# A change to a kernel

A Trainium2 kernel in raw Bass. Each change is traced through the code before it is run; then its result is given, and at the end why.

## The inputs

The reference program's inputs, by name, type and shape:

~~~text
L0_attn_x: float32 [4, 2048, 512]
L0_attn_ln_g: float32 [512]
L0_attn_ln_b: float32 [512]
L0_attn_W_qkv: float32 [512, 1536]
L0_attn_b_qkv: float32 [1536]
L0_attn_W_gate: float32 [512, 512]
L0_attn_b_gate: float32 [512]
L0_attn_W_proj: float32 [512, 512]
L0_attn_b_proj: float32 [512]
L0_ffn_U1: float32 [512, 128]
L0_ffn_V1: float32 [128, 2048]
L0_ffn_b1: float32 [2048]
L0_ffn_U2: float32 [2048, 128]
L0_ffn_V2: float32 [128, 512]
L0_ffn_b2: float32 [512]
~~~

## The kernel

This version passes the check below. Parts that the changes do not touch are left out, as marked.

~~~python
import concourse.bass as bass
from concourse import mybir
from contextlib import ExitStack
F32 = mybir.dt.float32
F32R = mybir.dt.float32r
ALU = mybir.AluOpType
ACT = mybir.ActivationFunctionType
AX = mybir.AxisListType
P = 128
BATCHES = 4
SEQ = 2048
DM = 512
HEAD = 32
DFF = 2048
RANK = 128
KT = DM // P
HPG = P // HEAD
FT = DFF // P
PAIRS = FT // 2
CHUNKS = BATCHES * SEQ // P
POSITIONS = SEQ // P
GROUP = 2 * P
GROUPS = CHUNKS // 2
EPS = 1e-5
NH = DM // HEAD
class Chunk:
    def __init__(self, p, off):
        self.p, self.off = p, off
        self.slot = off % 4
        self.half = off % 2
        m = 4 * p + off if isinstance(p, int) else None
        self.exists = m is None or 0 <= m < CHUNKS
        self.first = m is not None and m < BATCHES
        self.row = (p + off // 4) * P
    def done(self, per=1, i=1):
        return self.p * (4 * per) + (per * self.off + i)
    def dmas(self):
        return self.p * 16 + 16 * (self.off // 4 + 1)
class Group:
    def __init__(self, p, off):
        self.p, self.off = p, off
        g = 2 * p + off if isinstance(p, int) else None
        self.exists = g is None or 0 <= g < GROUPS
    def done(self, per=1, i=1):
        return self.p * (2 * per) + (per * self.off + i)
    def chunk(self, a):
        return Chunk(self.p, 2 * self.off + a)
def wait(eng, sem, value):
    if isinstance(value, int) and value <= 0:
        return
    eng.wait_ge(sem, value)
def is_last(p):
    return isinstance(p, int) and p == POSITIONS
def steps(step):
    for p in range(POSITIONS + 1):
        for b in range(BATCHES):
            step(p, b)
def block_kernel(nc, x, ln_g, ln_b, w_qkv, b_qkv, w_gate, b_gate, w_proj, b_proj,
                 u1, v1, b1, u2, v2, b2, x_turned, out, carry_dram, rows_dram):
    ctx = ExitStack()
    with ctx:
        def sb(name, shape, dt=F32):
            return ctx.enter_context(nc.sbuf_tensor(name, shape, dt))
        def sb_over(name, over, shape, dt):
            with nc.sbuf_tensor(name, shape, F32) as first:
                pass
            return first, sb(over, shape, dt)
        def sem(name):
            return ctx.enter_context(nc.semaphore(name))
# ... lines 70 to 75 left out
        GATE, KEY, QUERY, VALUE = range(4)
        bias = sb("bias", [P, 4, DM])
# ... lines 78 to 85 left out
        xs = sb("xs", [P, 4, DM])
        xt = sb("xt", [P, 2, KT, P])
        rows = sb("rows", [P, 2, P])
        x1s = sb("x1s", [P, 4, DM])
        zs = sb("zs", [P, DM])
        gate = sb("gate", [P, DM])
        keys = sb("keys", [P, 2, DM])
        values = sb("values", [P, 2, DM])
        queries = sb("queries", [P, DM])
# ... lines 95 to 97 left out
        stats, small = sb("stats", [P, 4, 6]), sb("small", [P, 4, 8])
# ... lines 99 to 102 left out
        zt_hi, zt_lo = sb("zt_hi", [P, KT, P], F32R), sb("zt_lo", [P, KT, P], F32R)
        query_t, key_t = sb("query_t", [P, KT, P]), sb("key_t", [P, KT, P])
        ot_hi, ot_lo = sb("ot_hi", [P, KT, P], F32R), sb("ot_lo", [P, KT, P], F32R)
        state_bd = sb("state_bd", [P, 4, KT, P])
        probs = sb("probs", [P, HPG, KT * P])
# ... lines 108 to 111 left out
        h_full, h_lo = sb_over("h_full", "h_lo", [P, 2, 2 * GROUP], F32R)
        lnb_wide = probs[:, 0, :].rearrange("p (k n) -> p k n", k=KT)
        def bank(name):
            return ctx.enter_context(nc.psum_tensor(name, [P, DM], F32))
        ps_a = bank("ps_a")
        ps_b = bank("ps_b")
        ps_t = bank("ps_t")
        ps_c = bank("ps_c")
        ps_d = bank("ps_d")
        ps_h = [bank("ps_h0"), bank("ps_h1")]
        ps_q = bank("ps_q")
        ps_scores = [ps_c, ps_d, ps_t, ps_a]
        names = """vectors_turned cols_ready stage_hi stage_lo stage_bias consts_pool state_zero
            biases late_biases vectors wide bias_ready
            x_stats x_small z_ready xb_ready zt_hi_ready zt_ready
            gate_done gate_evac gate_sig gate_scale_ready
            key_done key_steps key_ready key_hi_ready key_lo_ready
            query_done query_steps value_done value_ready
# ... lines 130 to 136 left out
        xt_in = [sem(f"xt_in{i}") for i in range(4)]
        rows_out = [sem(f"rows_out{i}") for i in range(4)]
        rows_in = [sem(f"rows_in{i}") for i in range(4)]
        stored = [sem(f"stored{i}") for i in range(4)]
        carry_out = [sem(f"carry_out{i}") for i in range(4)]
        stage_in = [sem(f"stage_in{i}") for i in range(6)]
        wq_v = w_qkv.rearrange("(k p) n -> k p n", p=P)
        wg_v = w_gate.rearrange("(k p) n -> k p n", p=P)
        tiles = [(wg_v[k, :, :], wx_hi[:, k, GATE, :], wx_lo[:, k, GATE, :], None, None) for k in range(KT)]
        for group, third in ((KEY, 1), (QUERY, 0), (VALUE, 2)):
# ... lines 147 to 150 left out
        flat = "p k n -> p (k n)"
# ... lines 152 to 162 left out
        FIRST = 4 * KT
        early_tiles = range(FIRST, FIRST + 3)
        late_tiles = [range(FIRST + 3, FIRST + 9), range(FIRST + 9, FIRST + 12), range(FIRST + 12, len(tiles))]
        def stage(t):
            i = t % 6
            return x1s[:, i, :] if i < 4 else h_full[:, i - 4, :]
        with_bias = [t for t, tile in enumerate(tiles) if tile[4] is not None]
        bias_order = [KEY, QUERY, VALUE]
        bias_banks = [ps_c, ps_d, ps_h[0]]
        block = ctx.enter_context(nc.Block())
        @block.sync
        def _(sp):
            def load_x(c):
                if not c.exists:
                    return
                wait(sp, s["x1_steps"], Chunk(c.p, c.off - 4).done(3, 1))
                sp.dma_start(xs[:, c.slot, :], x[c.slot, bass.ds(c.row, P), :]).then_inc(x_in[c.slot], 16)
                wait(sp, s["zt_ready"], Chunk(c.p, c.off - 2).done())
                sp.dma_start(xt[:, c.half, :, :].rearrange(flat), x_turned[c.slot, c.row // P, :, :])\
                    .then_inc(xt_in[c.slot], 16)
            def turn_rows(c):
                if not c.exists:
                    return
                sp.wait_ge(s["x_stats"], c.done(2, 2))
                sp.dma_start(rows_dram[c.slot, :].rearrange("(t a) -> t a", a=1), small[:, c.slot, 2:3]).then_inc(rows_out[c.slot], 16)
                sp.wait_ge(rows_out[c.slot], c.dmas())
                wait(sp, s["z_ready"], Chunk(c.p, c.off - 2).done())
                sp.dma_start(rows[:, c.half, :],
                             rows_dram[c.slot, :].rearrange("(a t) -> a t", a=1).broadcast_to([P, P]))\
                    .then_inc(rows_in[c.slot], 16)
            def store(c):
                sp.wait_ge(s["result_ready"], c.done())
                sp.dma_start(out[c.slot, bass.ds(c.row, P), :], x1s[:, c.slot, :]).then_inc(stored[c.slot], 16)
            at = 0
            for v, k in ((b1, FT), (ln_g, KT), (ln_b, KT)):
# ... lines 198 to 200 left out
            def load_tiles(ts):
                for t in ts:
                    src, slot = tiles[t][0], stage(t)
                    if t >= 6:
                        sp.wait_ge(s["stage_lo"], t - 5)
                        used = sum(w <= t - 6 for w in with_bias)
                        if used:
                            sp.wait_ge(s["stage_bias"], used)
                    dst = slot if len(src.shape) == 2 else slot.rearrange("p (k n) -> p k n", k=src.shape[1])
                    sp.dma_start(dst, src).then_inc(stage_in[t % 6], 16)
            load_x(Chunk(0, 0))
            load_tiles(range(6))
            turn_rows(Chunk(0, 0))
            load_tiles(range(6, 8))
            load_x(Chunk(0, 1))
            load_tiles(range(8, FIRST))
            load_x(Chunk(0, 2))
            load_tiles(range(FIRST, FIRST + 6))
            def step(p, b):
                turn_rows(Chunk(p, b + 1))
                if isinstance(p, int) and 4 * p + b < 2:
                    load_tiles((range(FIRST + 6, FIRST + 9), range(FIRST + 9, len(tiles)))[b])
                if b % 2:
                    g = Group(p, (b - 5) // 2)
                    for a in range(2):
                        if g.exists:
                            store(g.chunk(a))
                c = Chunk(p, b)
                if c.exists:
                    sp.wait_ge(s["den_steps"], c.done(6, 2))
                    sp.dma_start(carry_dram[c.slot:c.slot + 1, :], key_sums[P - 1:P, :])\
                        .then_inc(carry_out[c.slot], 16)
                after = Chunk(p, b + 1)
                if after.exists and not after.first:
                    sp.wait_ge(carry_out[c.slot], c.dmas())
                    sp.dma_start(key_sums[:, :], carry_dram[after.slot:after.slot + 1, :].broadcast_to([P, DM]))\
                        .then_inc(s["carry_in"], 16)
                load_x(Chunk(p, b + 3))
# ... lines 239 to 243 left out
        def _(pool):
            E = nc.gpsimd
# ... lines 246 to 259 left out
            def tiny(out_, a, b, op, sem_):
                E.tensor_tensor(out_, a, b, op).then_inc(sem_, 1)
            def small_stats(c):
                if not c.exists:
                    return
                var, r, done = small[:, c.slot, 3:4], small[:, c.slot, :], s["x_small"]
                pool.wait_ge(s["x_stats"], c.done(2, 2))
                wait(pool, s["value_ready"], Chunk(c.p, c.off - 4).done())
                tiny(r[:, 0:1], var, eps_col[:, :], ALU.add, done)
                pool.wait_ge(done, c.done(5, 1))
                tiny(r[:, 1:2], r[:, 0:1], minus_half[:, :], ALU.pow, done)
                tiny(r[:, 5:6], r[:, 0:1], eps_col[:, :], ALU.mult, done)
                pool.wait_ge(done, c.done(5, 3))
                tiny(r[:, 6:7], r[:, 5:6], var, ALU.add, done)
                pool.wait_ge(done, c.done(5, 4))
                tiny(r[:, 4:5], r[:, 6:7], minus_half[:, :], ALU.pow, done)
            def center(c):
                if not c.exists:
                    return
                mine = xt[:, c.half, :, :]
                pool.wait_ge(xt_in[c.slot], c.dmas())
                pool.wait_ge(rows_in[c.slot], c.dmas())
                E.tensor_tensor(mine, mine, rows[:, c.half, :].unsqueeze(1).broadcast_to([P, KT, P]),
                                ALU.subtract).then_inc(s["z_ready"], 1)
            def add_bias(c):
                if c.exists:
                    pool.wait_ge(s["x_stats"], c.done(2, 1))
                    E.tensor_tensor(xs[:, c.slot, :], xs[:, c.slot, :], bias_proj[:, :], ALU.add)\
                        .then_inc(s["xb_ready"], 1)
            pool.wait_ge(s["consts_pool"], 7)
            small_stats(Chunk(0, 0))
            center(Chunk(0, 0))
            small_stats(Chunk(0, 1))
            pool.wait_ge(s["late_biases"], 16 * 2)
            add_bias(Chunk(0, 0))
            def h_tail(g, i):
                pool.wait_ge(s["h_hi_ready"], g.done(PAIRS, i + 1))
                E.tensor_tensor(h_lo[:, i % 2, :], h_full[:, i % 2, :], h_hi[:, i % 2, :].bitcast(F32),
                                ALU.subtract).then_inc(s["h_lo_ready"], 1)
            def step(p, b):
                n, c, d = Chunk(p, b), Chunk(p, b - 1), Chunk(p, b - 2)
                ffn = Group(p, (b - 3) // 2) if b % 2 else Group(p, (b - 4) // 2)
                pairs = range(4) if b % 2 else range(4, 8)
                if d.exists:
                    pool.wait_ge(s["z1_ready"], d.done())
                    E.tensor_tensor(x1s[:, d.slot, :], x1s[:, d.slot, :], bias_out[:, :], ALU.add)\
                        .then_inc(s["x1b_ready"], 1)
                if b % 2 == 0:
                    center(Chunk(p, b + 1))
                    add_bias(Chunk(p, b + 1))
                if ffn.exists and b % 2 == 0 and not is_last(p):
                    h_tail(ffn, pairs[0])
                if n.exists:
                    eps_wide = eps_col[:, :].broadcast_to([P, DM])
                    pool.wait_ge(s["key_steps"], n.done(3, 3))
                    E.tensor_tensor(keys[:, n.half, :], keys[:, n.half, :], eps_wide, ALU.add)\
                        .then_inc(s["key_ready"], 1)
                if b % 2:
                    center(Chunk(p, b + 1))
                    add_bias(Chunk(p, b + 1))
                if ffn.exists and not is_last(p):
                    if b % 2:
                        h_tail(ffn, pairs[0])
                    h_tail(ffn, pairs[1])
                if n.exists:
                    pool.wait_ge(s["key_hi_ready"], n.done())
                    E.tensor_tensor(key_lo[:, :], keys[:, n.half, :], key_hi[:, :].bitcast(F32),
                                    ALU.subtract).then_inc(s["key_lo_ready"], 1)
                if ffn.exists and not is_last(p):
                    h_tail(ffn, pairs[2])
                    h_tail(ffn, pairs[3])
                if c.exists:
                    pool.wait_ge(s["x1_steps"], c.done(3, 3))
                    wait(pool, s["z1_ready"], d.done())
                    tiny(small1[:, 0:1], moments1[:, 1:2], eps_col[:, :], ALU.add, s["x1_small"])
                    pool.wait_ge(s["x1_small"], c.done(2, 1))
                    tiny(small1[:, 1:2], small1[:, 0:1], minus_half[:, :], ALU.pow, s["x1_small"])
                small_stats(Chunk(p, b + 2))
            steps(step)
        @block.scalar
        def _(act):
            E = nc.scalar
            act.dma_start(bias[:, GATE, :], b_gate.rearrange("(a n) -> a n", a=1).broadcast_to([P, DM]))\
                .then_inc(s["biases"], 16)
            act.wait_ge(s["vectors_turned"], 1)
            E.activation(cols[:, :], ps_q[:, 0:FT + 2 * KT], ACT.Copy).then_inc(s["cols_ready"], 1)
            act.wait_ge(s["cols_ready"], 1)
            def z_head(c):
                if c.exists:
                    act.wait_ge(s["z_ready"], c.done())
                    before = Chunk(c.p, c.off - 1)
                    if before.exists:
                        act.wait_ge(s["value_done"], before.done())
                    E.activation(zt_hi[:, :, :].rearrange(flat), xt[:, c.half, :, :].rearrange(flat), ACT.Copy)\
                        .then_inc(s["zt_hi_ready"], 1)
            def tile_heads(ts):
                for t in ts:
                    _, hi, _, k, _ = tiles[t]
                    act.wait_ge(stage_in[t % 6], 16 * (t // 6 + 1))
                    scale = 1.0 if k is None else g_cols[:, k:k + 1]
                    E.activation(hi, stage(t), ACT.Copy, scale=scale).then_inc(s["stage_hi"], 1)
            tile_heads(range(6))
            b_row = b_qkv.rearrange("(a n) -> a n", a=1)
            for group, third in ((KEY, 1), (QUERY, 0), (VALUE, 2)):
                act.dma_start(bias[:, group, :], b_row[:, third * DM:(third + 1) * DM].broadcast_to([P, DM]))\
                    .then_inc(s["biases"], 16)
            tile_heads(range(6, 8))
            z_head(Chunk(0, 0))
            tile_heads(range(8, FIRST))
            act.dma_start(bias_proj[:, :], b_proj.rearrange("(a n) -> a n", a=1).broadcast_to([P, DM]))\
                .then_inc(s["late_biases"], 16)
            act.dma_start(bias_out[:, :], b2.rearrange("(a n) -> a n", a=1).broadcast_to([P, DM]))\
                .then_inc(s["late_biases"], 16)
            def gelu(g, i):
                act.wait_ge(s["h_done"], g.done(PAIRS, i + 1))
                for a in range(2):
                    last = E.activation(h_full[:, i % 2, a * GROUP:(a + 1) * GROUP],
                                        ps_h[i % 2][:, a * GROUP:(a + 1) * GROUP], ACT.Gelu_apprx_tanh,
                                        bias=b1_cols[:, 2 * i + a:2 * i + a + 1])
                last.then_inc(s["h_full_ready"], 1)
            def step(p, b):
                n, c, d = Chunk(p, b), Chunk(p, b - 1), Chunk(p, b - 2)
                ffn = Group(p, (b - 3) // 2) if b % 2 else Group(p, (b - 4) // 2)
                pairs = range(4) if b % 2 else range(4, 8)
                if c.exists:
                    act.wait_ge(s["tq_done"], c.done())
                    E.activation(query_t[:, :, :].rearrange(flat), ps_t[:, :], ACT.Copy)\
                        .then_inc(s["query_t_ready"], 1)
                if n.exists:
                    act.wait_ge(s["gate_evac"], n.done())
                    E.activation(gate[:, :], gate[:, :], ACT.Sigmoid, accum_out=gate_sum[:, :])\
                        .then_inc(s["gate_sig"], 1)
                if isinstance(p, int) and 4 * p + b == 0:
                    tile_heads(early_tiles)
                if d.exists:
                    act.wait_ge(s["tx_done"], d.done())
                    E.activation(x1t_hi[:, :, d.half * P:(d.half + 1) * P],
                                 ps_t[:, :].rearrange("p (k n) -> p k n", k=KT), ACT.Copy)\
                        .then_inc(s["x1t_hi_ready"], 1)
                if c.exists:
                    act.wait_ge(s["tk_done"], c.done())
                    E.activation(key_t[:, :, :].rearrange(flat), ps_t[:, :], ACT.Copy)\
                        .then_inc(s["key_t_ready"], 1)
                if b % 2 and ffn.exists:
                    act.wait_ge(s["p_done"], ffn.done())
                    E.activation(pt_hi[:, :], ps_c[:, 0:GROUP], ACT.Copy).then_inc(s["pt_hi_ready"], 1)
                if ffn.exists and b % 2 == 0:
                    gelu(ffn, pairs[0])
                if ffn.exists and b % 2:
                    gelu(ffn, pairs[0])
                if ffn.exists:
                    gelu(ffn, pairs[1])
                if n.exists:
                    act.wait_ge(s["key_ready"], n.done())
                    E.activation(key_hi[:, :], keys[:, n.half, :], ACT.Copy).then_inc(s["key_hi_ready"], 1)
                if ffn.exists:
                    gelu(ffn, pairs[2])
                if c.exists:
                    act.wait_ge(s["ot_done"], c.done())
                    E.activation(ot_hi[:, :, :].rearrange(flat), ps_b[:, :], ACT.Copy)\
                        .then_inc(s["ot_hi_ready"], 1)
                z_head(Chunk(p, b + 1))
                if ffn.exists:
                    gelu(ffn, pairs[3])
                    if b % 2 == 0:
                        act.wait_ge(s["qacc_done"], ffn.done())
                        E.activation(qt_hi[:, :], ps_q[:, 0:GROUP], ACT.Copy).then_inc(s["qt_hi_ready"], 1)
                if isinstance(p, int) and 4 * p + b < 3:
                    tile_heads(late_tiles[b])
            steps(step)
        @block.vector
        def _(dve):
            E = nc.vector
            def x_stats_wait(c):
                if c.exists:
                    dve.wait_ge(x_in[c.slot], c.dmas())
                    before = Chunk(c.p, c.off - 4)
                    wait(dve, s["x_small"], before.done(5, 5))
                    if before.exists:
                        dve.wait_ge(rows_out[c.slot], before.dmas())
            def x_stats(c):
                if c.exists:
                    E.bn_stats(stats[:, c.slot, :], xs[:, c.slot, :]).then_inc(s["x_stats"], 1)
            def x_moments(c):
                if c.exists:
                    E.bn_aggr(small[:, c.slot, 2:4], stats[:, c.slot, :]).then_inc(s["x_stats"], 1)
            E.memset(state_bd[:, :, :, :].rearrange("p b k n -> p (b k n)"), 0.0).then_inc(s["state_zero"], 1)
            def first_stats(m):
                x_stats_wait(Chunk(0, m))
                x_stats(Chunk(0, m))
                dve.wait_ge(s["x_stats"], 2 * m + 1)
                x_moments(Chunk(0, m))
            first_stats(0)
            dve.wait_ge(s["cols_ready"], 1)
            def z_tail(c):
                if c.exists:
                    dve.wait_ge(s["zt_hi_ready"], c.done())
                    E.tensor_tensor(zt_lo[:, :, :].rearrange(flat), xt[:, c.half, :, :].rearrange(flat),
                                    zt_hi[:, :, :].rearrange(flat).bitcast(F32), ALU.subtract)\
                        .then_inc(s["zt_ready"], 1)
            def tile_tails(ts):
                for t in ts:
                    _, hi, lo, k, _ = tiles[t]
                    dve.wait_ge(s["stage_hi"], t + 1)
                    if k is None:
                        E.tensor_tensor(lo, stage(t), hi.bitcast(F32), ALU.subtract)\
                            .then_inc(s["stage_lo"], 1)
                    else:
                        E.scalar_tensor_tensor(out=lo, in0=stage(t), scalar=g_cols[:, k:k + 1],
                                               in1=hi.bitcast(F32), op0=ALU.mult, op1=ALU.subtract)\
                            .then_inc(s["stage_lo"], 1)
            tile_tails(range(8))
            z_tail(Chunk(0, 0))
            tile_tails(range(8, 10))
            first_stats(1)
            tile_tails(range(10, FIRST))
            dve.wait_ge(s["biases"], 16 * 4)
            for i, group in enumerate(bias_order):
                dve.wait_ge(s["stage_bias"], KT * (i + 1))
                ps = bias_banks[i]
                E.tensor_tensor(bias[:, group, :], ps[:, :], bias[:, group, :], ALU.add)\
                    .then_inc(s["bias_ready"], 1)
            dve.wait_ge(s["bias_ready"], 3)
            def squared_relu(n, done, chain, ps, group, dst, between=lambda: None):
                dve.wait_ge(done, n.done())
                E.scalar_tensor_tensor(out=dst, in0=ps[:, :], scalar=small[:, n.slot, 4:5],
                                       in1=bias[:, group, :], op0=ALU.mult, op1=ALU.add).then_inc(chain, 1)
                dve.wait_ge(chain, n.done(3, 1))
                E.scalar_tensor_tensor(out=dst, in0=dst, scalar=gate_scale[:, 1:2], in1=gate[:, :],
                                       op0=ALU.mult, op1=ALU.mult).then_inc(chain, 1)
                between()
                dve.wait_ge(chain, n.done(3, 2))
                E.scalar_tensor_tensor(out=dst, in0=dst, scalar=0.0, in1=dst, op0=ALU.max, op1=ALU.mult)\
                    .then_inc(chain, 1)
            def h_head(g, i, tail=False):
                dve.wait_ge(s["h_full_ready"], g.done(PAIRS, i + 1))
                E.tensor_copy(h_hi[:, i % 2, :], h_full[:, i % 2, :]).then_inc(s["h_hi_ready"], 1)
                if tail:
                    dve.wait_ge(s["h_hi_ready"], g.done(PAIRS, i + 1))
                    dve.wait_ge(s["h_lo_ready"], g.done(PAIRS, i))
                    E.tensor_tensor(h_lo[:, i % 2, :], h_full[:, i % 2, :], h_hi[:, i % 2, :].bitcast(F32),
                                    ALU.subtract).then_inc(s["h_lo_ready"], 1)
            def step(p, b):
# ... lines 503 to 506 left out
                def x1t_tail():
                    if d.exists:
                        dve.wait_ge(s["x1t_hi_ready"], d.done())
                        part = slice(d.half * P, (d.half + 1) * P)
                        E.tensor_tensor(x1t_lo[:, :, part], ps_t[:, :].rearrange("p (k n) -> p k n", k=KT),
                                        x1t_hi[:, :, part].bitcast(F32), ALU.subtract).then_inc(s["x1t_ready"], 1)
                if n.exists:
                    dve.wait_ge(s["gate_done"], n.done())
                    dve.wait_ge(s["x_small"], n.done(5, 2))
                    E.scalar_tensor_tensor(out=gate[:, :], in0=ps_b[:, :], scalar=small[:, n.slot, 1:2],
                                           in1=bias[:, GATE, :], op0=ALU.mult, op1=ALU.add)\
                        .then_inc(s["gate_evac"], 1)
# ... lines 519 to 522 left out
                    E.reciprocal(gate_scale[:, 1:2], gate_scale[:, 0:1]).then_inc(s["gate_scale_ready"], 1)
                    dve.wait_ge(s["gate_scale_ready"], n.done(2, 2))
                    dve.wait_ge(s["x_small"], n.done(5, 5))
                    squared_relu(n, s["key_done"], s["key_steps"], ps_a, KEY, keys[:, n.half, :],
                                 x1t_tail)
                else:
                    x1t_tail()
# ... lines 530 to 539 left out
                if n.exists:
                    if c.exists:
                        dve.wait_ge(s["tq_done"], c.done())
                    squared_relu(n, s["query_done"], s["query_steps"], ps_b, QUERY, queries[:, :])
                if b % 2 and ffn.exists:
                    dve.wait_ge(s["pt_hi_ready"], ffn.done())
                    E.tensor_tensor(pt_lo[:, :], ps_c[:, 0:GROUP], pt_hi[:, :].bitcast(F32), ALU.subtract)\
                        .then_inc(s["pt_ready"], 1)
                if ffn.exists and b % 2 == 0:
                    h_head(ffn, pairs[0], finishing)
                if n.exists:
                    dve.wait_ge(s["value_done"], n.done())
                    E.scalar_tensor_tensor(out=values[:, n.half, :], in0=ps_a[:, :],
                                           scalar=small[:, n.slot, 4:5], in1=bias[:, VALUE, :],
                                           op0=ALU.mult, op1=ALU.add).then_inc(s["value_ready"], 1)
                if isinstance(p, int) and 4 * p + b == 0:
                    tile_tails(early_tiles)
# ... lines 557 to 579 left out
                        .then_inc(s["ot_ready"], 1)
                elif ffn.exists:
                    h_head(ffn, pairs[2], finishing)
                z_tail(Chunk(p, b + 1))
                if ffn.exists:
                    h_head(ffn, pairs[3], finishing)
                if n.exists:
                    den_steps = s["den_steps"]
                    dve.wait_ge(s["sums_done"], n.done())
                    if c.exists:
                        dve.wait_ge(carry_out[c.slot], c.dmas())
                    if n.first:
                        E.tensor_copy(key_sums[:, :], ps_b[:, :]).then_inc(den_steps, 1)
                    else:
                        dve.wait_ge(s["carry_in"], Chunk(n.p, n.off - 4).done(16, 16))
                        E.tensor_tensor(key_sums[:, :], ps_b[:, :], key_sums[:, :], ALU.add).then_inc(den_steps, 1)
                    dve.wait_ge(den_steps, n.done(6, 1))
                    dve.wait_ge(s["query_steps"], n.done(3, 3))
                    E.scalar_tensor_tensor(out=gate[:, :], in0=queries[:, :], scalar=EPS, in1=key_sums[:, :],
                                           op0=ALU.add, op1=ALU.mult).then_inc(den_steps, 1)
                    dve.wait_ge(den_steps, n.done(6, 2))
                    E.tensor_reduce(den[:, 0, :], gate[:, :].rearrange("p (h d) -> p h d", d=HEAD), AX.X,
# ... lines 602 to 645 left out
        def _(pe):
            E = nc.tensor
            def product(ps, weights, moving, start=True, stop=True):
                last = len(weights) - 1
                for i, ((wh, wl), (mh, ml)) in enumerate(zip(weights, moving)):
                    E.matmul(ps, wh, mh, start=start and i == 0, stop=False)
                    E.matmul(ps, wh, ml, start=False, stop=False)
                    mm = E.matmul(ps, wl, mh, start=False, stop=stop and i == last)
                return mm
            def transpose4(src, done):
                for k in range(KT):
                    mm = E.transpose(ps_t[:, k * P:(k + 1) * P], src[:, k * P:(k + 1) * P], ident[:, :])
                mm.then_inc(done, 1)
            def project(group, ps, done):
                product(ps[:, :], [(zt_hi[:, k, :], zt_lo[:, k, :]) for k in range(KT)],
                        [(wx_hi[:, k, group, :], wx_lo[:, k, group, :]) for k in range(KT)]).then_inc(done, 1)
            pe.wait_ge(s["vectors"], 48)
            pe.wait_ge(s["consts_pool"], 7)
            rows = FT + 2 * KT
            E.transpose(ps_q[:, 0:rows], vector_rows, ident[0:rows, 0:rows]).then_inc(s["vectors_turned"], 1)
            def bias_products(i):
                if i == 0:
                    pe.wait_ge(s["wide"], KT)
                for t in with_bias[KT * i:KT * (i + 1)]:
                    k = tiles[t][3]
                    pe.wait_ge(stage_in[t % 6], 16 * (t // 6 + 1))
                    E.matmul(bias_banks[i][:, :], lnb_wide[:, k, :], stage(t), start=k == 0, stop=k == KT - 1)\
                        .then_inc(s["stage_bias"], 1)
            bias_products(0)
            def h_pair(g, i):
                if i == 0:
                    pe.wait_ge(s["pt_ready"], g.done())
                if i >= 2:
                    pe.wait_ge(s["h_full_ready"], g.done(PAIRS, i - 1))
                else:
                    wait(pe, s["h_full_ready"], Group(g.p, g.off - 1).done(PAIRS, PAIRS - 1 + i))
                for a in range(2):
                    j = 2 * i + a
                    mm = product(ps_h[i % 2][:, a * GROUP:(a + 1) * GROUP], [(v1_hi[:, j, :], v1_lo[:, j, :])],
                                 [(pt_hi[:, :], pt_lo[:, :])])
                mm.then_inc(s["h_done"], 1)
            def q_pair(g, i):
                pe.wait_ge(s["h_lo_ready"], g.done(PAIRS, i + 1))
                if i == 0:
                    wait(pe, s["qt_ready"], Group(g.p, g.off - 1).done())
                cols = [slice(a * GROUP, (a + 1) * GROUP) for a in range(2)]
                mm = product(ps_q[:, 0:GROUP], [(u2_hi[:, 2 * i + a, :], u2_lo[:, 2 * i + a, :]) for a in range(2)],
                             [(h_hi[:, i % 2, q], h_lo[:, i % 2, q]) for q in cols],
                             start=i == 0, stop=i == PAIRS - 1)
                if i == PAIRS - 1:
                    mm.then_inc(s["qacc_done"], 1)
            def step(p, b):
# ... lines 698 to 701 left out
                if n.exists:
                    pe.wait_ge(s["zt_ready"], n.done())
                    if c.exists:
                        pe.wait_ge(s["den_steps"], c.done(6, 1))
                    else:
                        bias_products(1)
                        pe.wait_ge(s["stage_lo"], KT)
                    project(GATE, ps_b, s["gate_done"])
                    if not c.exists:
                        bias_products(2)
                        pe.wait_ge(s["stage_lo"], 2 * KT)
                if c.exists:
                    pe.wait_ge(s["den_steps"], c.done(6, 6))
                    if d.exists:
                        pe.wait_ge(s["probs_ready"], d.done(HPG, HPG))
                    transpose4(queries, s["tq_done"])
                if n.exists:
                    if d.exists:
                        pe.wait_ge(s["x1_steps"], d.done(3, 1))
                    project(KEY, ps_a, s["key_done"])
                    if not c.exists:
                        pe.wait_ge(s["stage_lo"], FIRST)
                if d.exists:
                    pe.wait_ge(s["z1_ready"], d.done())
                    if c.exists:
                        pe.wait_ge(s["query_t_ready"], c.done())
                    else:
                        pe.wait_ge(s["probs_ready"], d.done(HPG, HPG))
                    transpose4(zs, s["tx_done"])
                if result is not None and result.exists:
# ... lines 732 to 752 left out
                if b % 2 and ffn.exists:
                    if isinstance(p, int) and p == 0:
                        pe.wait_ge(s["stage_lo"], len(tiles))
                    pe.wait_ge(s["x1t_ready"], d.done())
                    pe.wait_ge(s["state_ready"], d.done())
# ... lines 758 to 761 left out
                if ffn.exists and b % 2 == 0:
                    h_pair(ffn, pairs[0])
                if n.exists:
                    pe.wait_ge(s["key_steps"], n.done(3, 1))
                    project(VALUE, ps_a, s["value_done"])
                if ffn.exists and b % 2:
                    h_pair(ffn, pairs[0])
                if ffn.exists:
                    h_pair(ffn, pairs[1])
                if c.exists:
# ... lines 772 to 775 left out
                    if not c.first:
                        pe.wait_ge(s["state_ready"], Chunk(c.p, c.off - 4).done())
                    if not c.first:
                        for ft in range(KT):
# ... lines 780 to 849 left out
_INS = ['L0_attn_x', 'L0_attn_ln_g', 'L0_attn_ln_b', 'L0_attn_W_qkv', 'L0_attn_b_qkv', 'L0_attn_W_gate',
        'L0_attn_b_gate', 'L0_attn_W_proj', 'L0_attn_b_proj', 'L0_ffn_U1', 'L0_ffn_V1', 'L0_ffn_b1',
        'L0_ffn_U2', 'L0_ffn_V2', 'L0_ffn_b2']
def kernel(**inputs):
# ... lines 854 to 859 left out
    for name in _INS:
        a = _np.ascontiguousarray(inputs[name])
        arrays[name] = a
        args.append(nc.dram_tensor(name, a.shape, _mybir.dt.from_np(a.dtype), kind="ExternalInput").ap())
    x = arrays["L0_attn_x"].reshape(BATCHES, POSITIONS, P, KT, P)
    arrays["x_turned"] = _np.ascontiguousarray(x.transpose(0, 1, 4, 3, 2)).reshape(BATCHES, POSITIONS, P, DM)
    args.append(nc.dram_tensor("x_turned", (BATCHES, POSITIONS, P, DM), _mybir.dt.float32, kind="ExternalInput").ap())
    out = nc.dram_tensor("out", (BATCHES, SEQ, DM), _mybir.dt.float32, kind="ExternalOutput").ap()
    carry_dram = nc.dram_tensor("carry_rows", (BATCHES, DM), _mybir.dt.float32, kind="Internal").ap()
    rows_dram = nc.dram_tensor("turned_rows", (BATCHES, P), _mybir.dt.float32, kind="Internal").ap()
# ... lines 870 to 873 left out
~~~

## The check

Each version is built for the chip and then run in the instruction-level simulator with its race detector on. The run must end, and the outputs must be finite and agree with the reference within bounds. A version can fail by a data race, a semaphore race, a deadlock, NaN or inf, wrong values, a read of memory that it has not written, or a refusal by the build. The simulator fills memory that was never written with NaN and refuses most reads of bytes that still belong to an earlier tile.

## Change 1, to the kernel above

~~~diff
--- before.py
+++ after.py
@@ -36,6 +36,8 @@
         return self.p * (4 * per) + (per * self.off + i)
     def dmas(self):
         return self.p * 16 + 16 * (self.off // 4 + 1)
+    def turned(self):
+        return self.dmas() - (16 if self.slot == 0 else 0)
 class Group:
     def __init__(self, p, off):
         self.p, self.off = p, off
@@ -121,9 +123,9 @@
         ps_h = [bank("ps_h0"), bank("ps_h1")]
         ps_q = bank("ps_q")
         ps_scores = [ps_c, ps_d, ps_t, ps_a]
-        names = """vectors_turned cols_ready stage_hi stage_lo stage_bias consts_pool state_zero
+        names = """gate_bias vectors_turned cols_ready stage_hi stage_lo stage_bias consts_pool state_zero
             biases late_biases vectors wide bias_ready
-            x_stats x_small z_ready xb_ready zt_hi_ready zt_ready
+            x_stats x_small z_ready xb_ready tz_done zt_hi_ready zt_ready
             gate_done gate_evac gate_sig gate_scale_ready
             key_done key_steps key_ready key_hi_ready key_lo_ready
             query_done query_steps value_done value_ready
@@ -139,7 +141,7 @@
         rows_in = [sem(f"rows_in{i}") for i in range(4)]
         stored = [sem(f"stored{i}") for i in range(4)]
         carry_out = [sem(f"carry_out{i}") for i in range(4)]
-        stage_in = [sem(f"stage_in{i}") for i in range(6)]
+        stage_in = [sem(f"stage_in{i}") for i in range(4 * KT)]
         wq_v = w_qkv.rearrange("(k p) n -> k p n", p=P)
         wg_v = w_gate.rearrange("(k p) n -> k p n", p=P)
         tiles = [(wg_v[k, :, :], wx_hi[:, k, GATE, :], wx_lo[:, k, GATE, :], None, None) for k in range(KT)]
@@ -163,9 +165,17 @@
         FIRST = 4 * KT
         early_tiles = range(FIRST, FIRST + 3)
         late_tiles = [range(FIRST + 3, FIRST + 9), range(FIRST + 9, FIRST + 12), range(FIRST + 12, len(tiles))]
+        RING = 6
+        stages = [x1s[:, i, :] for i in range(4)] + [h_full[:, i, :] for i in range(2)]
+        stages += [keys[:, i, :] for i in range(2)] + [queries[:, :]]
+        stages += [probs[:, i, :] for i in range(1, HPG)] + [values[:, i, :] for i in range(2)]
+        stages += [t_[:, :, :].rearrange(flat) for t_ in (query_t, key_t)]
+        def stage_of(t):
+            return t if t < FIRST else t % RING
         def stage(t):
-            i = t % 6
-            return x1s[:, i, :] if i < 4 else h_full[:, i - 4, :]
+            return stages[stage_of(t)]
+        def tile_landed(eng, t):
+            eng.wait_ge(stage_in[stage_of(t)], 16 if t < FIRST else 16 * ((t - FIRST) // RING + 2))
         with_bias = [t for t, tile in enumerate(tiles) if tile[4] is not None]
         bias_order = [KEY, QUERY, VALUE]
         bias_banks = [ps_c, ps_d, ps_h[0]]
@@ -178,6 +188,9 @@
                 wait(sp, s["x1_steps"], Chunk(c.p, c.off - 4).done(3, 1))
                 sp.dma_start(xs[:, c.slot, :], x[c.slot, bass.ds(c.row, P), :]).then_inc(x_in[c.slot], 16)
                 wait(sp, s["zt_ready"], Chunk(c.p, c.off - 2).done())
+                if c.p or c.off:
+                    load_turned(c)
+            def load_turned(c):
                 sp.dma_start(xt[:, c.half, :, :].rearrange(flat), x_turned[c.slot, c.row // P, :, :])\
                     .then_inc(xt_in[c.slot], 16)
             def turn_rows(c):
@@ -185,7 +198,7 @@
                     return
                 sp.wait_ge(s["x_stats"], c.done(2, 2))
                 sp.dma_start(rows_dram[c.slot, :].rearrange("(t a) -> t a", a=1), small[:, c.slot, 2:3]).then_inc(rows_out[c.slot], 16)
-                sp.wait_ge(rows_out[c.slot], c.dmas())
+                sp.wait_ge(rows_out[c.slot], c.turned())
                 wait(sp, s["z_ready"], Chunk(c.p, c.off - 2).done())
                 sp.dma_start(rows[:, c.half, :],
                              rows_dram[c.slot, :].rearrange("(a t) -> a t", a=1).broadcast_to([P, P]))\
@@ -201,19 +214,18 @@
             def load_tiles(ts):
                 for t in ts:
                     src, slot = tiles[t][0], stage(t)
-                    if t >= 6:
-                        sp.wait_ge(s["stage_lo"], t - 5)
-                        used = sum(w <= t - 6 for w in with_bias)
+                    if t >= FIRST:
+                        before = t % RING if t < FIRST + RING else t - RING
+                        sp.wait_ge(s["stage_lo"], before + 1)
+                        used = sum(w <= before for w in with_bias)
                         if used:
                             sp.wait_ge(s["stage_bias"], used)
                     dst = slot if len(src.shape) == 2 else slot.rearrange("p (k n) -> p k n", k=src.shape[1])
-                    sp.dma_start(dst, src).then_inc(stage_in[t % 6], 16)
+                    sp.dma_start(dst, src).then_inc(stage_in[stage_of(t)], 16)
             load_x(Chunk(0, 0))
-            load_tiles(range(6))
-            turn_rows(Chunk(0, 0))
-            load_tiles(range(6, 8))
+            load_tiles(range(2 * KT))
             load_x(Chunk(0, 1))
-            load_tiles(range(8, FIRST))
+            load_tiles(range(2 * KT, FIRST))
             load_x(Chunk(0, 2))
             load_tiles(range(FIRST, FIRST + 6))
             def step(p, b):
@@ -277,8 +289,8 @@
                 if not c.exists:
                     return
                 mine = xt[:, c.half, :, :]
-                pool.wait_ge(xt_in[c.slot], c.dmas())
-                pool.wait_ge(rows_in[c.slot], c.dmas())
+                pool.wait_ge(xt_in[c.slot], c.turned())
+                pool.wait_ge(rows_in[c.slot], c.turned())
                 E.tensor_tensor(mine, mine, rows[:, c.half, :].unsqueeze(1).broadcast_to([P, KT, P]),
                                 ALU.subtract).then_inc(s["z_ready"], 1)
             def add_bias(c):
@@ -288,7 +300,6 @@
                         .then_inc(s["xb_ready"], 1)
             pool.wait_ge(s["consts_pool"], 7)
             small_stats(Chunk(0, 0))
-            center(Chunk(0, 0))
             small_stats(Chunk(0, 1))
             pool.wait_ge(s["late_biases"], 16 * 2)
             add_bias(Chunk(0, 0))
@@ -304,9 +315,6 @@
                     pool.wait_ge(s["z1_ready"], d.done())
                     E.tensor_tensor(x1s[:, d.slot, :], x1s[:, d.slot, :], bias_out[:, :], ALU.add)\
                         .then_inc(s["x1b_ready"], 1)
-                if b % 2 == 0:
-                    center(Chunk(p, b + 1))
-                    add_bias(Chunk(p, b + 1))
                 if ffn.exists and b % 2 == 0 and not is_last(p):
                     h_tail(ffn, pairs[0])
                 if n.exists:
@@ -314,19 +322,19 @@
                     pool.wait_ge(s["key_steps"], n.done(3, 3))
                     E.tensor_tensor(keys[:, n.half, :], keys[:, n.half, :], eps_wide, ALU.add)\
                         .then_inc(s["key_ready"], 1)
-                if b % 2:
-                    center(Chunk(p, b + 1))
-                    add_bias(Chunk(p, b + 1))
                 if ffn.exists and not is_last(p):
                     if b % 2:
                         h_tail(ffn, pairs[0])
                     h_tail(ffn, pairs[1])
+                add_bias(Chunk(p, b + 1))
                 if n.exists:
                     pool.wait_ge(s["key_hi_ready"], n.done())
                     E.tensor_tensor(key_lo[:, :], keys[:, n.half, :], key_hi[:, :].bitcast(F32),
                                     ALU.subtract).then_inc(s["key_lo_ready"], 1)
                 if ffn.exists and not is_last(p):
                     h_tail(ffn, pairs[2])
+                center(Chunk(p, b + 1))
+                if ffn.exists and not is_last(p):
                     h_tail(ffn, pairs[3])
                 if c.exists:
                     pool.wait_ge(s["x1_steps"], c.done(3, 3))
@@ -340,32 +348,36 @@
         def _(act):
             E = nc.scalar
             act.dma_start(bias[:, GATE, :], b_gate.rearrange("(a n) -> a n", a=1).broadcast_to([P, DM]))\
-                .then_inc(s["biases"], 16)
+                .then_inc(s["gate_bias"], 16)
             act.wait_ge(s["vectors_turned"], 1)
             E.activation(cols[:, :], ps_q[:, 0:FT + 2 * KT], ACT.Copy).then_inc(s["cols_ready"], 1)
             act.wait_ge(s["cols_ready"], 1)
             def z_head(c):
-                if c.exists:
+                if not c.exists:
+                    return
+                before = Chunk(c.p, c.off - 1)
+                if before.exists:
                     act.wait_ge(s["z_ready"], c.done())
-                    before = Chunk(c.p, c.off - 1)
-                    if before.exists:
-                        act.wait_ge(s["value_done"], before.done())
-                    E.activation(zt_hi[:, :, :].rearrange(flat), xt[:, c.half, :, :].rearrange(flat), ACT.Copy)\
-                        .then_inc(s["zt_hi_ready"], 1)
+                    act.wait_ge(s["value_done"], before.done())
+                    turned = xt[:, c.half, :, :].rearrange(flat)
+                else:
+                    act.wait_ge(s["tz_done"], c.done())
+                    turned = ps_t[:, :]
+                E.activation(zt_hi[:, :, :].rearrange(flat), turned, ACT.Copy).then_inc(s["zt_hi_ready"], 1)
             def tile_heads(ts):
                 for t in ts:
                     _, hi, _, k, _ = tiles[t]
-                    act.wait_ge(stage_in[t % 6], 16 * (t // 6 + 1))
+                    tile_landed(act, t)
                     scale = 1.0 if k is None else g_cols[:, k:k + 1]
                     E.activation(hi, stage(t), ACT.Copy, scale=scale).then_inc(s["stage_hi"], 1)
-            tile_heads(range(6))
+            tile_heads(range(KT))
+            z_head(Chunk(0, 0))
+            tile_heads(range(KT, 2 * KT))
             b_row = b_qkv.rearrange("(a n) -> a n", a=1)
             for group, third in ((KEY, 1), (QUERY, 0), (VALUE, 2)):
                 act.dma_start(bias[:, group, :], b_row[:, third * DM:(third + 1) * DM].broadcast_to([P, DM]))\
                     .then_inc(s["biases"], 16)
-            tile_heads(range(6, 8))
-            z_head(Chunk(0, 0))
-            tile_heads(range(8, FIRST))
+            tile_heads(range(2 * KT, FIRST))
             act.dma_start(bias_proj[:, :], b_proj.rearrange("(a n) -> a n", a=1).broadcast_to([P, DM]))\
                 .then_inc(s["late_biases"], 16)
             act.dma_start(bias_out[:, :], b2.rearrange("(a n) -> a n", a=1).broadcast_to([P, DM]))\
@@ -418,9 +430,10 @@
                     act.wait_ge(s["ot_done"], c.done())
                     E.activation(ot_hi[:, :, :].rearrange(flat), ps_b[:, :], ACT.Copy)\
                         .then_inc(s["ot_hi_ready"], 1)
+                if ffn.exists:
+                    gelu(ffn, pairs[3])
                 z_head(Chunk(p, b + 1))
                 if ffn.exists:
-                    gelu(ffn, pairs[3])
                     if b % 2 == 0:
                         act.wait_ge(s["qacc_done"], ffn.done())
                         E.activation(qt_hi[:, :], ps_q[:, 0:GROUP], ACT.Copy).then_inc(s["qt_hi_ready"], 1)
@@ -436,13 +449,16 @@
                     before = Chunk(c.p, c.off - 4)
                     wait(dve, s["x_small"], before.done(5, 5))
                     if before.exists:
-                        dve.wait_ge(rows_out[c.slot], before.dmas())
+                        wait(dve, rows_out[c.slot], before.turned())
             def x_stats(c):
                 if c.exists:
                     E.bn_stats(stats[:, c.slot, :], xs[:, c.slot, :]).then_inc(s["x_stats"], 1)
             def x_moments(c):
                 if c.exists:
                     E.bn_aggr(small[:, c.slot, 2:4], stats[:, c.slot, :]).then_inc(s["x_stats"], 1)
+            def x_norm(c):
+                E.tensor_scalar(zs[:, :], xs[:, c.slot, :], small[:, c.slot, 2:3], None, ALU.subtract)\
+                    .then_inc(s["z_ready"], 1)
             E.memset(state_bd[:, :, :, :].rearrange("p b k n -> p (b k n)"), 0.0).then_inc(s["state_zero"], 1)
             def first_stats(m):
                 x_stats_wait(Chunk(0, m))
@@ -450,11 +466,14 @@
                 dve.wait_ge(s["x_stats"], 2 * m + 1)
                 x_moments(Chunk(0, m))
             first_stats(0)
+            dve.wait_ge(s["x_stats"], 2)
+            x_norm(Chunk(0, 0))
             dve.wait_ge(s["cols_ready"], 1)
             def z_tail(c):
                 if c.exists:
                     dve.wait_ge(s["zt_hi_ready"], c.done())
-                    E.tensor_tensor(zt_lo[:, :, :].rearrange(flat), xt[:, c.half, :, :].rearrange(flat),
+                    turned = xt[:, c.half, :, :].rearrange(flat) if c.p or c.off else ps_t[:, :]
+                    E.tensor_tensor(zt_lo[:, :, :].rearrange(flat), turned,
                                     zt_hi[:, :, :].rearrange(flat).bitcast(F32), ALU.subtract)\
                         .then_inc(s["zt_ready"], 1)
             def tile_tails(ts):
@@ -468,18 +487,17 @@
                         E.scalar_tensor_tensor(out=lo, in0=stage(t), scalar=g_cols[:, k:k + 1],
                                                in1=hi.bitcast(F32), op0=ALU.mult, op1=ALU.subtract)\
                             .then_inc(s["stage_lo"], 1)
-            tile_tails(range(8))
+            tile_tails(range(KT))
             z_tail(Chunk(0, 0))
-            tile_tails(range(8, 10))
+            tile_tails(range(KT, 10))
             first_stats(1)
             tile_tails(range(10, FIRST))
-            dve.wait_ge(s["biases"], 16 * 4)
-            for i, group in enumerate(bias_order):
+            def add_rows(i):
+                dve.wait_ge(s["biases"], 16 * 3)
                 dve.wait_ge(s["stage_bias"], KT * (i + 1))
-                ps = bias_banks[i]
-                E.tensor_tensor(bias[:, group, :], ps[:, :], bias[:, group, :], ALU.add)\
-                    .then_inc(s["bias_ready"], 1)
-            dve.wait_ge(s["bias_ready"], 3)
+                mine = bias[:, bias_order[i], :]
+                E.tensor_tensor(mine, bias_banks[i][:, :], mine, ALU.add).then_inc(s["bias_ready"], 1)
+                dve.wait_ge(s["bias_ready"], i + 1)
             def squared_relu(n, done, chain, ps, group, dst, between=lambda: None):
                 dve.wait_ge(done, n.done())
                 E.scalar_tensor_tensor(out=dst, in0=ps[:, :], scalar=small[:, n.slot, 4:5],
@@ -512,6 +530,8 @@
                                         x1t_hi[:, :, part].bitcast(F32), ALU.subtract).then_inc(s["x1t_ready"], 1)
                 if n.exists:
                     dve.wait_ge(s["gate_done"], n.done())
+                    if not c.exists:
+                        dve.wait_ge(s["gate_bias"], 16)
                     dve.wait_ge(s["x_small"], n.done(5, 2))
                     E.scalar_tensor_tensor(out=gate[:, :], in0=ps_b[:, :], scalar=small[:, n.slot, 1:2],
                                            in1=bias[:, GATE, :], op0=ALU.mult, op1=ALU.add)\
@@ -523,6 +543,8 @@
                     E.reciprocal(gate_scale[:, 1:2], gate_scale[:, 0:1]).then_inc(s["gate_scale_ready"], 1)
                     dve.wait_ge(s["gate_scale_ready"], n.done(2, 2))
                     dve.wait_ge(s["x_small"], n.done(5, 5))
+                    if not c.exists:
+                        add_rows(0)
                     squared_relu(n, s["key_done"], s["key_steps"], ps_a, KEY, keys[:, n.half, :],
                                  x1t_tail)
                 else:
@@ -540,6 +562,8 @@
                 if n.exists:
                     if c.exists:
                         dve.wait_ge(s["tq_done"], c.done())
+                    else:
+                        add_rows(1)
                     squared_relu(n, s["query_done"], s["query_steps"], ps_b, QUERY, queries[:, :])
                 if b % 2 and ffn.exists:
                     dve.wait_ge(s["pt_hi_ready"], ffn.done())
@@ -548,6 +572,8 @@
                 if ffn.exists and b % 2 == 0:
                     h_head(ffn, pairs[0], finishing)
                 if n.exists:
+                    if not c.exists:
+                        add_rows(2)
                     dve.wait_ge(s["value_done"], n.done())
                     E.scalar_tensor_tensor(out=values[:, n.half, :], in0=ps_a[:, :],
                                            scalar=small[:, n.slot, 4:5], in1=bias[:, VALUE, :],
@@ -580,9 +606,9 @@
                         .then_inc(s["ot_ready"], 1)
                 elif ffn.exists:
                     h_head(ffn, pairs[2], finishing)
+                if ffn.exists:
+                    h_head(ffn, pairs[3], finishing)
                 z_tail(Chunk(p, b + 1))
-                if ffn.exists:
-                    h_head(ffn, pairs[3], finishing)
                 if n.exists:
                     den_steps = s["den_steps"]
                     dve.wait_ge(s["sums_done"], n.done())
@@ -668,10 +694,11 @@
                     pe.wait_ge(s["wide"], KT)
                 for t in with_bias[KT * i:KT * (i + 1)]:
                     k = tiles[t][3]
-                    pe.wait_ge(stage_in[t % 6], 16 * (t // 6 + 1))
+                    tile_landed(pe, t)
                     E.matmul(bias_banks[i][:, :], lnb_wide[:, k, :], stage(t), start=k == 0, stop=k == KT - 1)\
                         .then_inc(s["stage_bias"], 1)
-            bias_products(0)
+            pe.wait_ge(s["z_ready"], 1)
+            transpose4(zs, s["tz_done"])
             def h_pair(g, i):
                 if i == 0:
                     pe.wait_ge(s["pt_ready"], g.done())
@@ -704,11 +731,10 @@
                     if c.exists:
                         pe.wait_ge(s["den_steps"], c.done(6, 1))
                     else:
-                        bias_products(1)
                         pe.wait_ge(s["stage_lo"], KT)
                     project(GATE, ps_b, s["gate_done"])
                     if not c.exists:
-                        bias_products(2)
+                        bias_products(0)
                         pe.wait_ge(s["stage_lo"], 2 * KT)
                 if c.exists:
                     pe.wait_ge(s["den_steps"], c.done(6, 6))
@@ -720,7 +746,8 @@
                         pe.wait_ge(s["x1_steps"], d.done(3, 1))
                     project(KEY, ps_a, s["key_done"])
                     if not c.exists:
-                        pe.wait_ge(s["stage_lo"], FIRST)
+                        bias_products(1)
+                        pe.wait_ge(s["stage_lo"], 3 * KT)
                 if d.exists:
                     pe.wait_ge(s["z1_ready"], d.done())
                     if c.exists:
@@ -762,6 +789,9 @@
                 if ffn.exists and b % 2 == 0:
                     h_pair(ffn, pairs[0])
                 if n.exists:
+                    if not c.exists:
+                        bias_products(2)
+                        pe.wait_ge(s["stage_lo"], FIRST)
                     pe.wait_ge(s["key_steps"], n.done(3, 1))
                     project(VALUE, ps_a, s["value_done"])
                 if ffn.exists and b % 2:
~~~

### Trace

1. Hunks in order.
- `turned()`: `dmas()` less 16 for slot 0.
- Names: new `gate_bias` and `tz_done`. `stage_in` grows from 6 to 16.
- Staging: tiles 0 to 15 get their own buffers, from `x1s`, `h_full`, `keys`, `queries`, `probs[1..3]`, `values`, `query_t` and `key_t`. Later tiles use `t % 6`.
- SP: chunk 0 skips its `xt` load and its `turn_rows`. Tile waits are recomputed.
- Pool: `center(Chunk(0, 0))` is gone, and `center` and `add_bias` move later in the step.
- ACT: the gate bias has its own semaphore. Chunk 0's `z_head` reads `ps_t`. The steady `z_head` follows `gelu(pairs[3])`.
- DVE: `x_norm` writes `zs`. `z_tail` of chunk 0 reads `ps_t`. `add_rows(i)` is spread over step 0. `z_tail` follows `h_head(pairs[3])`.
- PE: `zs` is transposed into `ps_t`, and `bias_products` moves into step 0.

2. Do the stage slots count correctly? The list has 4+2+2+1+3+2+2 = 16 entries, equal to `FIRST`. Tiles 16..21 take slots 4, 5, 0, 1, 2, 3, and `before = t % RING` names the same slots. Tile 22 takes slot 4 with `before` = 16, the previous tenant. `tile_landed` asks 16 for tiles below 16, 32 for tiles 16..21 and 48 for tile 22, matching the number of DMAs into each slot. `stage_in[6..15]` are used once. The counts agree.

3. Can tile 16 overwrite `h_full[0]` while PE reads tile 4? The printed loop visits KEY, QUERY, VALUE, and `bias_products` reads `with_bias` in fours, so the biased tiles are 4..15. The wait is `stage_lo >= 5` and `stage_bias >= 1`; tile 17 waits 6 and 2. Tiles 18..21 hold over gate tiles 0..3, which PE does not read directly. Tile 22 waits for 17 and 12. ACT's head read precedes `stage_lo` through `stage_hi`. This closes. The earlier waits on `stage_in[4]` for 16 are also ordered before tile 16's increments, by those same `stage_lo` and `stage_bias` waits.

4. Are the borrowed buffers free of their old contents before real use?
- `keys[0]` is written in DVE's first `squared_relu`, after `add_rows(0)` (`stage_bias >= 4`) and after `key_done`, whose PE producer waited for `stage_lo >= 8`.
- `queries` is written after `add_rows(1)` (8) and `query_done`. The QUERY projection is not printed, but DVE's waits on its own `bias_ready` in `add_rows` cover its earlier tails, each of which had `stage_hi` waited.
- `values[0]` follows `add_rows(2)` (12) and `value_done`, after `stage_lo >= FIRST`.
- `query_t` and `key_t` are written by ACT in step 1 after `tq_done` and `tk_done`, behind PE's step 0.
- `keys[1]` and `values[1]` wait for step 1.
- `probs[0]` is `lnb_wide` and is left out of the stages. The writers of `probs` are left out; the printed waits on `probs_ready` name chunk `d`. The printed lines show no conflict.

5. Do the moved bias products deadlock? PE step 0 runs: `zt_ready >= 1`, `stage_lo >= 4`, GATE, products 0 into `ps_c`, `stage_lo >= 8`, KEY, products 1 into `ps_d`, then products 2 into `ps_h[0]` before VALUE. DVE runs gate evacuation, `add_rows(0)`, key, `add_rows(1)`, query, `add_rows(2)`, value. Each DVE wait names products issued by PE before the projection DVE then consumes. PE's `key_steps >= 1` before VALUE comes after products 2 and needs only products 0. SP has loaded tiles 0..15 with no stage wait, and its `zt_ready >= 1` for chunk 2 needs no later SP work. Its `stage_bias >= 2` needs GATE only. Nothing here forms a cycle.

6. Can PE rewrite a bias bank before DVE has read it? In step 1 PE first waits `den_steps` for chunk 0, incremented on DVE after `add_rows(2)`, whose `bias_ready` waits show all three reads complete. The printed step 0 work writes `ps_b` and `ps_a`. Lines of PE's step are left out and are not guessed.

7. Chunk 0's new path. `first_stats(0)` gives `x_stats` = 2, which DVE waits for before `x_norm` reads `small[:, 0, 2:3]`. The operands are SBUF fp32 with a [P, 1] scalar. PE waits `z_ready >= 1`, transposes `zs`, and increments `tz_done` on the last transpose; PE matmuls complete in program order, per the Trainium skill's TensorE page. ACT waits `tz_done`, and DVE's `z_tail` waits `zt_hi_ready`, so the two reads of bank `ps_t` do not collide. PE's next printed write to `ps_t` comes after `zt_ready`. The result is x minus its mean, turned, as `center` made.

8. Can Pool's `add_bias(Chunk(0, 0))` change `xs[0]` under `x_norm`? Its own wait is only `x_stats >= 1`, which does not cover `x_norm`. But `small_stats(Chunk(0, 1))` before it waits `x_stats >= 4`. DVE produces that after `z_tail(Chunk(0, 0))` waited for `zt_hi_ready`, which came from `tz_done`, which came from `x_norm`'s completed `z_ready`. The order is closed by completions, not by the queue.

9. Two engines now increment `z_ready`. Could Pool's first increment satisfy PE's wait for 1? Pool's `center(Chunk(0, 1))` follows `key_steps >= 3`, which needs PE's KEY, itself after that wait. Chunk 1 then reads 2 everywhere. No ambiguity.

10. DMA counts without chunk 0. Chunk 4 as `Chunk(0, 4)` gives `dmas()` = 32 and `turned()` = 16, its first transfer. `Chunk(1, 0)` gives the same 16. Chunk 60 gives 256 - 16 = 240, its fifteenth. Slots 1..3 are unchanged. `before.turned()` for chunk 0 is 0, and `wait` skips it. No DMA reads chunk 0's mean, so nothing needed that wait.

11. Moved steady work, middle step b. `center(b+1)` needs `rows_in` from SP's `turn_rows(b+1)`, at the head of SP's step b, and `h_tail(pairs[2])`. DVE issues `h_head(pairs[2])` before `z_tail`. ACT runs `gelu(pairs[3])` before `z_head`; that gelu needs PE `h_done`, and printed PE code does not wait for `zt_ready(b+1)` until step b+1. Pool's `h_tail(pairs[3])` follows `center`, which waits only for DMAs. No cycle appears. At p = 16 chunks do not exist, so these calls return. `zt_hi` is still guarded by `value_done`. `add_bias(b+1)` still completes in step b, and its `x_stats` wait is unchanged.

12. Bias semaphores: gate 16 on `gate_bias`, the others 48 on `biases`; DVE waits for each before first use. For the early DMA into `zs`-like scratch, the definition of `vector_rows` is left out, so whether it shares `zs` or a staging buffer cannot be checked.

13. Weighing: the riskiest new access is `x_norm` reading `xs[0]` beside Pool's in-place bias add, closed by `pool.wait_ge(s["x_stats"], c.done(2, 2))` of chunk 1 behind `z_tail`'s wait. Buffer reuse is closed by the `add_rows` waits. No fault was found in the printed lines; the remaining risk is in unseen aliases. The forecast is a pass.

Verdict before the run: it passes the check (chance of passing: 82 in 100).

### Result

The version passed the check.

## Why change 1 passed

A near version deadlocked:

~~~text
DeadlockException: Deadlock detected!
simulate(): machine quiescent with 19 timeline(s) still parked — deadlock:
  core 0 I-11130: parked on SemWait { wait: SyncWait { sync_type: semaphore, id: 149, ant_name: Some("z1_ready"), wait_mode: sem_ge_imm, wait_value: Some(2), wait_reg: None }, receive_overhead_ns: 12 }
  core 0 I-1147: parked on SemWait { wait: SyncWait { sync_type: semaphore, id: 147, ant_name: Some("x1_steps"), wait_mode: sem_ge_imm, wait_value: Some(6), wait_reg: None }, receive_overhead_ns: 8 }
[cut]
~~~

From that version to this one:

~~~diff
--- before.py
+++ after.py
@@ -37,4 +37,6 @@
     def dmas(self):
         return self.p * 16 + 16 * (self.off // 4 + 1)
+    def turned(self):
+        return self.dmas() - (16 if self.slot == 0 else 0)
 class Group:
     def __init__(self, p, off):
@@ -197,5 +199,5 @@
                 sp.wait_ge(s["x_stats"], c.done(2, 2))
                 sp.dma_start(rows_dram[c.slot, :].rearrange("(t a) -> t a", a=1), small[:, c.slot, 2:3]).then_inc(rows_out[c.slot], 16)
-                sp.wait_ge(rows_out[c.slot], c.dmas())
+                sp.wait_ge(rows_out[c.slot], c.turned())
                 wait(sp, s["z_ready"], Chunk(c.p, c.off - 2).done())
                 sp.dma_start(rows[:, c.half, :],
@@ -288,6 +290,6 @@
                     return
                 mine = xt[:, c.half, :, :]
-                pool.wait_ge(xt_in[c.slot], c.dmas())
-                pool.wait_ge(rows_in[c.slot], c.dmas())
+                pool.wait_ge(xt_in[c.slot], c.turned())
+                pool.wait_ge(rows_in[c.slot], c.turned())
                 E.tensor_tensor(mine, mine, rows[:, c.half, :].unsqueeze(1).broadcast_to([P, KT, P]),
                                 ALU.subtract).then_inc(s["z_ready"], 1)
@@ -448,5 +450,5 @@
                     wait(dve, s["x_small"], before.done(5, 5))
                     if before.exists:
-                        dve.wait_ge(rows_out[c.slot], before.dmas())
+                        wait(dve, rows_out[c.slot], before.turned())
             def x_stats(c):
                 if c.exists:
~~~

Chunk 0's mean is now removed by `x_norm` and its turn is made by `transpose4(zs, s["tz_done"])`. SP therefore issues no `xt`, `rows_dram` or `rows` transfer for it, and `xt_in[0]`, `rows_out[0]` and `rows_in[0]` each run 16 behind `dmas()`. `return self.dmas() - (16 if self.slot == 0 else 0)` keeps the waits right: chunk 4's first such transfers bring each semaphore to 16, and `turned()` asks 16. Chunk 60 asks 240, after fifteen transfers. Slots 1 to 3 skip nothing.

The near version waited on `dmas()`. For chunk 4, DVE's `dve.wait_ge(rows_out[c.slot], before.dmas())` asks 16 for chunk 0's transfer. That transfer is never issued, and chunk 4's own must wait in `turn_rows` for the statistics DVE is holding back. SP and Pool would next ask 32 where 16 can arrive.

The message shows waits for `z1_ready` at 2 and `x1_steps` at 6, both chunk 1 counts. They are likely downstream of DVE parked at chunk 4's statistics; the printed part names no `rows_out` wait, and the DVE call site is left out. In this version the same wait has value 0 for chunk 0, and `wait` skips it. Code arithmetic decides the case: a wait may ask only for increments that are issued.

On a chip. No chip run of this version is shown, and a pass in the simulator leaves that open.

The trace in hindsight. The forecast was right. Step 10 decided it: 16 for chunk 4, 240 for chunk 60 and a skipped wait for chunk 0 all recount correctly, though step 13 ranked `x_norm` as riskier.

Two false statements, both in step 5. SP's `stage_bias >= 2` does not need "GATE only": the increments come from the first two matmuls of `bias_products(0)`, which follow GATE and also wait for `wide` at `KT` and for tiles 4 and 5 to land; none of this needs later SP work. The other is that `key_steps >= 1` "needs only products 0". It also needs `biases` at 48, `gate_scale_ready`, `x_small` at 5 and `key_done` at 1; none depends on PE's later VALUE work, so no cycle follows.

Step 3's tiles 4..15 rest partly on left-out tile lines, as do step 4 on the `probs` writers, step 6 on PE's step and step 12 on `vector_rows`. The pass settles those doubts for the simulator.

To carry over. When one chunk stops issuing a DMA in a kernel whose waits use closed-form running counts, recompute every wait on each affected semaphore for that slot's next chunk and last chunk. Include the reuse waits that name the skipped chunk itself.
